# A change to a kernel

A Trainium2 kernel in raw Bass. Each change is traced through the code before it is run; then its result is given, and at the end why.

## The kernel

This version passes the check below. Parts that the changes do not touch are left out, as marked.

~~~python
from contextlib import ExitStack
import concourse.bass as bass
from concourse import mybir
F32 = mybir.dt.float32
BF16 = mybir.dt.bfloat16
F16 = mybir.dt.float16
I32 = mybir.dt.int32
ALU = mybir.AluOpType
ACT = mybir.ActivationFunctionType
AX = mybir.AxisListType
P = 128
D = 256
# ... lines 13 to 18 left out
GROUPS = 2
BY_SOURCE, BY_TARGET = 0, 1
# ... lines 21 to 32 left out
        self.last = n - (self.tiles - 1) * TILE
# ... lines 34 to 41 left out
        self.most_turns = max(2, -(-self.cols // 4))
# ... lines 43 to 45 left out
def over_tiles(eng, plan, lag, step, slots=2):
    turns = plan.tiles // slots
    def turn(i, fixed):
        for u in range(slots):
            def at(l):
                back, slot = divmod(u - l, slots)
                turn_of = i + back
                if fixed and not 0 <= turn_of * slots + slot < plan.tiles:
                    return None
                if slots == 2:
                    return turn_of, slot
                return turn_of * 2 + slot // 2, slot % 2, turn_of, slot
            step(at)
    head = lag // slots + 1
    for i in range(head):
        turn(i, True)
    last = turns if plan.tiles % slots else turns - 1
    with eng.Fori(head, last) as i:
        turn(i, False)
    for i in range(last, (plan.tiles - 1 + lag) // slots + 1):
        turn(i, True)
def over_columns(eng, turns, lag, step):
    assert lag < SLOTS
    def turn(i, first, after):
        for k in range(SLOTS if not after else lag):
            def at(l):
                back, slot = divmod(k - l, SLOTS)
                if (first and back < 0) or (after and back == 0):
# ... lines 74 to 77 left out
    with eng.Fori(1, turns) as i:
        turn(i, False, False)
    turn(turns, False, True)
def row_moments(v, dve, hold, x, stats, moments, stats_ready, moments_ready, i):
    for j in range(ROWS):
        last = v.bn_stats(stats[:, j, :], x[:, j, :])
    last.then_inc(stats_ready, 1)
    hold(dve, stats_ready, i + 1)
    for j in range(ROWS):
        last = v.bn_aggr(moments[:, j, :], stats[:, j, :])
    last.then_inc(moments_ready, 1)
def row_scales(v, dve, moments, std, rstd, shift, std_ready, rstd_ready, shift_ready, i):
    dve.wait_ge(std_ready, i + 1)
    v.reciprocal(rstd[:, :], std[:, :]).then_inc(rstd_ready, 1)
    dve.wait_ge(rstd_ready, i + 1)
    v.scalar_tensor_tensor(shift[:, :], moments[:, :, 0], -1.0, rstd[:, :], ALU.mult, ALU.mult).then_inc(shift_ready, 1)
def build(nc, x, src, dst, w1, b1, gamma, beta, w2, b2, w_gcn, b_gcn,
# ... lines 95 to 100 stand in the diff
    y_table = dram("y_table", [TAB, D])
    agg_table = dram("agg_table", [TAB + 2 * P, D])
    x1_table = dram("x1_table", [TAB, D])
# ... lines 104 to 106 left out
    with ExitStack() as ctx:
        def sb(name, shape, dt=F32, where=ctx):
            return where.enter_context(nc.sbuf_tensor(name, shape, dt))
        in_use = []
        def sem(name):
            in_use.append(nc.alloc_semaphore(name))
            return in_use[-1]
        def pool_dma_sem(name):
            return nc.alloc_semaphore(name)
        def end_part():
            with nc.Block() as block:
                @block.sync
                def _(sp):
# ... lines 120 to 127 left out
        spare = sb("spare", [P, 3])
        lane = sb("lane", [P, max(P, NT * ROWS)], F16)
# ... lines 130 to 138 left out
        b_agg = sb("b_agg", [P, D])
        eps_col = sb("eps_col", [P, 1])
        one_col = sb("one_col", [P, 1])
# ... lines 142 to 152 stand in the diff
        def hold(eng, s, value):
            eng.wait_ge(s, value)
# ... lines 155 to 169 stand in the diff
            wg_n = sb("wg_n", [P, KC, D], where=part)
            wg_t = sb("wg_t", [P, KC, D], where=part)
            w_qkv = sb("w_qkv", [P, KC, 3 * D], where=part)
            w_power = sb("w_power", [P, KC * 3 * D], I32, where=part)
# ... lines 174 to 177 left out
            edges = sb("edges", [P, 2, COLS], I32, where=part)
            work_i = sb("work_i", [P, 2, COLS], I32, where=part)
            place = sb("place", [P, COLS], I32, where=part)
            edges_f = sb("edges_f", [P, 2, COLS], where=part)
# ... lines 182 to 195 stand in the diff
            edges_loaded = sem("edges_loaded")
            const_ready = sem("const_ready")
            turned = sem("weights_turned")
            copied = sem("weights_copied")
            mixed = sem("weights_mixed")
            chain = sem("prep_chain")
            counted = sem("edges_counted")
            stocked = sem("edges_stocked")
# ... lines 204 to 211 stand in the diff
                @block.sync
                def _(sp):
                    def halves(w):
# ... lines 215 to 224 left out
                    with nc.allow_non_contiguous_dma(reason="a few hundred words, once"):
# ... lines 226 to 231 left out
                        for i, e in enumerate((src, dst)):
                            lo = full // 16 * 16
                            for a, b in ((0, lo), (lo, full)):
                                if a < b:
                                    sp.dma_start(edges[a:b, i, 0:per], e[a * per:b * per].rearrange("(p c) -> p c", c=per)).then_inc(edges_loaded, 16)
                                    n += 1
                            if rest:
                                sp.dma_start(edges[full:full + 1, i, 0:rest], e[full * per:plan.e].rearrange("(p c) -> p c", p=1)).then_inc(edges_loaded, 16)
# ... lines 240 to 246 left out
                def _(pool):
                    pool.iota(edges[:, :, :], [[0, 2 * COLS]], base=plan.n, channel_multiplier=1).then_inc(pads_ready, 1)
                    pool.iota(place[:, :], [[1, COLS]], base=0, channel_multiplier=0).then_inc(const_ready, 1)
                    for i, base in enumerate((plan.n, TAB, TAB + P)):
                        pool.iota(spare[:, i:i + 1], [[0, 1]], base=base, channel_multiplier=1,
# ... lines 252 to 259 left out
                    for m in (BY_SOURCE, BY_TARGET):
                        pool.memset(packed_i[m][:, :, :, :], 0).then_inc(const_ready, 1)
# ... lines 262 to 268 left out
                    pool.partition_all_reduce(w_peaks[:, :], w_peak[:, :], P, bass.bass_isa.ReduceOp.max).then_inc(w_peaks_ready, 1)
                    pool.wait_ge(counted, 2 * GROUPS)
                    pool.partition_all_reduce(most[:, :], counts[:, :], P, bass.bass_isa.ReduceOp.max).then_inc(most_ready, 1)
                @block.tensor
                def _(pe):
# ... lines 274 to 291 left out
                def _(act):
# ... lines 293 to 299 left out
                def _(dve):
                    done = [0]
                    def link(ins):
                        done[0] += 1
                        ins.then_inc(vchain, 1)
                        dve.wait_ge(vchain, done[0])
# ... lines 306 to 310 left out
                    link(v.tensor_scalar(w_power[:, :], w_flat.bitcast(I32), 0x7F800000, None, ALU.bitwise_and))
                    v.reduce_max(w_peak[:, :], w_power[:, :].bitcast(F32), axis=AX.X).then_inc(w_peak_ready, 1)
                    v.tensor_scalar(work_i[:, 0, :], edges[:, 1, :], 2, P - 1, ALU.logical_shift_right, ALU.bitwise_and)
                    link(v.tensor_scalar(work_i[:, 1, :], edges[:, 1, :], 9, 2, ALU.logical_shift_right, ALU.logical_shift_left))
                    link(v.tensor_copy(dst_lo[:, :], work_i[:, 0, :]))
                    v.tensor_copy(dst_hi[:, :], work_i[:, 1, :])
                    link(v.tensor_copy(edges_f[:, :, :], edges[:, :, :]))
# ... lines 318 to 324 stand in the diff
                    link(v.tensor_scalar(odd[:, :, 0, :], odd[:, :, 1, :], -1.0, 1.0, ALU.mult, ALU.add))
                    link(v.tensor_scalar(place[:, :], place[:, :], 16, 0x40000000, ALU.logical_shift_left, ALU.bitwise_or))
                    for i in range(2):
                        link(v.tensor_tensor(edges[:, i, :], edges[:, i, :], place[:, :], ALU.bitwise_or))
                    for m in (BY_SOURCE, BY_TARGET):
                        for g in range(GROUPS):
                            at = m * GROUPS + g
# ... lines 332 to 341 stand in the diff
                    link(v.tensor_scalar(w_flat, w_flat, w_scale[:, 0:1], None, ALU.mult))
                    link(v.tensor_copy(w_qkv_hi[:, :, :], w_qkv[:, :, :]))
# ... lines 344 to 370 stand in the diff
            xb = [sb(f"a_x{u}", [P, ROWS, D], where=part) for u in two]
            stats = [sb(f"a_stats{u}", [P, ROWS, 6], where=part) for u in two]
            moments = [sb(f"a_moments{u}", [P, ROWS, 2], where=part) for u in two]
# ... lines 374 to 381 left out
            hot_hi = [sb(f"hot_hi{w}", [P, third, NT * ROWS], F16, where=part) for w in two]
            hot_lo = [sb(f"hot_lo{w}", [P, third, 2, P], F16, where=part) for w in two]
            bn_stats = sb("bn_stats", [P, KC, NT * 6], where=part)
# ... lines 385 to 404 left out
            hist_ps = [part.enter_context(nc.psum_tensor(f"hist_ps{i}", [P, NT * ROWS], F32)) for i in two]
            with ExitStack() as inner, nc.Block() as block:
# ... lines 407 to 409 left out
                def _(sp):
                    def step(at):
                        if (here := at(0)) is None:
                            return
                        i, u = here
                        tile = i * 2 + u
                        sp.wait_ge(hn_ready[u], i)
                        if isinstance(tile, int) and tile == NT - 1:
                            rows = x[tile * TILE:plan.n, :].rearrange("(p r) d -> p (r d)", r=ROWS)
                            sp.dma_start(xb[u][0:plan.last_p, :, :].rearrange("p r d -> p (r d)"), rows).then_inc(x_loaded[u], 16)
                        else:
                            sp.dma_start(xb[u][:, :, :].rearrange("p r d -> p (r d)"), row_block(x, tile)).then_inc(x_loaded[u], 16)
                    over_tiles(sp, plan, 0, step)
                @block.gpsimd
                def _(pool):
                    pool.memset(zero[:, :], 0.0).then_inc(zero_ready, 1)
                    pool.wait_ge(zero_ready, 1)
                    def step(at):
                        if at(3) is None:
                            return
                        i, u = at(3)
                        tile = i * 2 + u
                        hold(pool, h1_ready[u], i + 1)
                        pool.dma_start(h1_table[bass.ds(tile * P, P), :], h1[u][:, :, :].rearrange("p k c -> p (k c)")).then_inc(h1_stored[u], 16)
                    over_tiles(pool, plan, 3, step)
                    for u in two:
                        pool.wait_ge(h1_stored[u], 16 * (NT // 2))
# ... lines 437 to 440 left out
                def _(act):
# ... lines 442 to 469 left out
                    over_tiles(act, plan, 3, step)
                @block.tensor
                def _(pe):
                    def step(at):
                        if at(1) is not None:
                            i, u = at(1)
                            tile = i * 2 + u
                            fixed = isinstance(tile, int)
                            for w in two:
                                pe.wait_ge(hot_ready[w], tile + 1)
                                for c in range(third):
                                    first = fixed and tile == 0 and w == 0 and c == 0
                                    end = fixed and tile == NT - 1 and w == 1 and c == third - 1
                                    for b in two:
                                        last = nc.tensor.matmul(hist_ps[b][:, :], hot_lo[w][:, c, b, :], hot_hi[w][:, c, :],
                                                                start=first, stop=end)
# ... lines 486 to 502 left out
                    over_tiles(pe, plan, 2, step)
                @block.vector
                def _(dve):
                    v = nc.vector
                    def one_hots(tile, w):
                        hold(dve, hot_used[w], tile)
                        for c in range(third):
# ... lines 510 to 517 stand in the diff
                            i, u = at(0)
                            tile = i * 2 + u
                            dve.wait_ge(x_loaded[u], 16 * i + 16)
                            dve.wait_ge(hn_ready[u], i)
                            row_moments(v, dve, hold, xb[u], stats[u], moments[u], stats_ready[u], moments_ready[u], i)
# ... lines 523 to 527 left out
                        if at(4) is not None:
                            i, u = at(4)
                            t2 = i * 2 + u
                            hold(dve, h1_ready[u], i + 1)
                            for oc in range(KC):
                                seen = h1[u][:, oc, :]
                                if isinstance(t2, int) and t2 == NT - 1:
                                    seen = seen.rearrange("p (j q) -> p j q", j=ROWS)[:, :, 0:plan.last_p]
                                last = v.bn_stats(bn_stats[:, oc, bass.ds(t2 * 6, 6)], seen)
                            last.then_inc(h1_counted[u], 1)
                    over_tiles(dve, plan, 4, step)
# ... lines 539 to 542 left out
            self_weight = sb("self_weight", [P, NT * ROWS], where=part)
            h1_loaded = [sem(f"b_h1_loaded{u}") for u in two]
            hb_ready = [sem(f"hb_ready{u}") for u in two]
            mix_product = [sem(f"mix_product{u}") for u in two]
            mix_ready = [sem(f"mix_ready{u}") for u in two]
            y_ready = [sem(f"y_ready{u}") for u in two]
# ... lines 549 to 554 stand in the diff
            with ExitStack() as inner, nc.Block() as block:
                mix_ps = [inner.enter_context(nc.psum_tensor(f"mix_ps{u}", [P, ROWS * D], F32)) for u in two]
                @block.sync
                def _(sp):
                    def step(at):
                        i, u = at(0)
                        sp.wait_ge(hb_ready[u], i)
                        sp.dma_start(h1[u][:, :, :].rearrange("p k c -> p (k c)"),
                                     h1_table[bass.ds((i * 2 + u) * P, P), :]).then_inc(h1_loaded[u], 16)
                    over_tiles(sp, plan, 0, step)
                @block.scalar
                def _(act):
# ... lines 567 to 570 left out
                    def step(at):
# ... lines 572 to 579 left out
                        if at(2) is not None:
                            i, u = at(2)
                            tile = i * 2 + u
                            hold(act, mix_ready[u], i + 1)
                            hold(act, agg_stored[u], 16 * i)
                            for j in range(ROWS):
                                last = nc.scalar.activation(agg_out[u][:, j, :], mix[u][:, j, :], ACT.Copy,
                                                            scale=self_weight[:, bass.ds(tile * ROWS + j, 1)])
                            last.then_inc(agg_ready[u], 1)
                    over_tiles(act, plan, 2, step)
                @block.tensor
                def _(pe):
                    def step(at):
                        i, u = at(0)
                        pe.wait_ge(hb_ready[u], i + 1)
                        pe.wait_ge(mix_ready[u], i)
                        for j in range(ROWS):
                            for kc in range(KC):
                                last = nc.tensor.matmul(mix_ps[u][:, j * D:(j + 1) * D], hb[u][:, kc, j * P:(j + 1) * P],
                                                        w_mix[:, kc, :], start=kc == 0, stop=kc == KC - 1)
                        last.then_inc(mix_product[u], 1)
                    over_tiles(pe, plan, 0, step)
                @block.vector
                def _(dve):
                    v = nc.vector
                    v.tensor_scalar(dinv[:, :], hist_ps[0][:, :], 1.0, None, ALU.add).then_inc(b_chain, 1)
# ... lines 606 to 612 left out
                    v.scalar_tensor_tensor(self_weight[:, :], n_self[:, :], 1.0, dinv[:, :], ALU.add, ALU.mult)
                    v.tensor_tensor(bn_scale[:, :], bn_scale[:, :], bn_in[:, 1, :], ALU.mult).then_inc(b_chain, 1)
                    dve.wait_ge(b_chain, 7)
                    v.scalar_tensor_tensor(bn_shift[:, :], bn_moments[:, :, 0], -1.0, bn_scale[:, :], ALU.mult, ALU.mult).then_inc(b_chain, 1)
                    dve.wait_ge(b_chain, 8)
                    v.tensor_tensor(bn_shift[:, :], bn_shift[:, :], bn_in[:, 2, :], ALU.add).then_inc(bn_ready, 1)
                    def step(at):
                        i, u = at(0)
                        tile = i * 2 + u
                        dve.wait_ge(mix_product[u], i + 1)
                        dve.wait_ge(agg_ready[u], i)
                        v.tensor_tensor(mix[u][:, :, :], mix_ps[u][:, :].rearrange("p (j d) -> p j d", j=ROWS),
                                        b_mix[:, :].unsqueeze(1).to_broadcast([P, ROWS, D]), ALU.add).then_inc(mix_ready[u], 1)
                        dve.wait_ge(mix_ready[u], i + 1)
                        dve.wait_ge(y_stored[u], 16 * i)
                        for j in range(ROWS):
# ... lines 629 to 635 stand in the diff
                        i, u = at(0)
                        tile = i * 2 + u
                        for ready, rows, table, stored in ((y_ready, y_out, y_table, y_stored),
                                                           (agg_ready, agg_out, agg_table, agg_stored)):
                            hold(pool, ready[u], i + 1)
                            pool.dma_start(row_block(table, tile), rows[u][:, :, :].rearrange("p r d -> p (r d)")).then_inc(stored[u], 16)
                    over_tiles(pool, plan, 0, step)
                    for u in two:
                        pool.wait_ge(y_stored[u], 16 * (NT // 2))
                        pool.wait_ge(agg_stored[u], 16 * (NT // 2))
        end_part()
        eight = range(SLOTS)
        def column_parts(name, key, where):
            return {
                "key": key,
                "ends": [sb(f"{name}_ends{k}", [P, 2], I32, where) for k in eight],
# ... lines 652 to 656 left out
                "goal": [sb(f"{name}_goal{k}", [P, 1], I32, where) for k in eight],
# ... lines 658 to 668 left out
        def wait_past(eng, s, value):
            if not isinstance(value, int) or value > 0:
                eng.wait_ge(s, value)
        def load_turns(eng, key):
            return eng.value_load(more_turns[0:1, key:key + 1], min_val=0, max_val=plan.most_turns - 2) + 2
        def stage_column(dve, c, column):
            i, k = column
            g, key = k % GROUPS, c["key"]
            at = bass.ds(i * (SLOTS // GROUPS) + k // GROUPS, 1)
            hold(dve, c["scattered"][k], i * 16)
            nc.vector.tensor_copy(c["ends"][k][:, :], packed_i[key][:, :, g, at].rearrange("p a o -> p (a o)"))
            nc.vector.tensor_copy(c["keys"][k][:, 0:1], packed_f[key][:, g, at])
            nc.vector.tensor_scalar(c["keys"][k][:, 1:2], packed_f[key][:, g, at], spare[:, 1 + k % 2:2 + k % 2], None,
# ... lines 682 to 688 left out
        def compare_keys(dve, c, column, write_same):
# ... lines 690 to 694 left out
            nc.vector.scalar_tensor_tensor(c["rank_of"][k % 2][:, :], across, keys[:, 0:1], earlier[:, :], ALU.is_equal, ALU.mult,
                                           accum_out=c["rank"][k][:, 0:1]).then_inc(c["ranked"], 1)
        def find_goals(act, c, column):
# ... lines 698 to 702 left out
            nc.scalar.activation(c["goal"][k][:, :], c["leads"][k][:, :], ACT.Identity, bias=spare[:, 1 + k % 2:2 + k % 2],
                                 scale=c["keys"][k][:, 1:2]).then_inc(c["goal_ready"], 1)
        def gather(rows, table, index):
            return nc.gpsimd.indirect_dma_start(out=rows, out_offset=None, in_=table,
                                                in_offset=bass.IndirectOffsetOnAxis(ap=index, axis=0))
        def scatter(table, index, rows, **how):
            return nc.gpsimd.indirect_dma_start(out=table, out_offset=bass.IndirectOffsetOnAxis(ap=index, axis=0),
                                                in_=rows, in_offset=None, **how)
        with ExitStack() as part, nc.Block() as block:
            c = column_parts("gcn", BY_TARGET, part)
            got = [sb(f"gcn_got{k}", [P, D], where=part) for k in eight]
            summed = [sb(f"gcn_summed{k}", [P, D], where=part) for k in eight]
            sum_ps = [part.enter_context(nc.psum_tensor(f"gcn_sum_ps{k}", [P, 512], F32)) for k in range(2)]
# ... lines 716 to 723 stand in the diff
            summed_ready = sem("gcn_summed_ready")
            @block.gpsimd
            def _(pool):
                turns = load_turns(pool, BY_TARGET)
                def step(at):
                    if (col := at(1)) is not None:
                        i, k = col
                        hold(pool, c["staged"], number(col))
                        gather(got[k][:, :], y_table, c["ends"][k][:, 0:1]).then_inc(gathered[k], 16)
                    if (col := at(4)) is not None:
                        i, k = col
                        hold(pool, summed_ready, number(col))
                        if (two_back := at(6)) is not None:
                            hold(pool, c["scattered"][two_back[1]], two_back[0] * 16 + 16)
                        hold(pool, c["goal_ready"], number(col))
                        scatter(agg_table, c["goal"][k][:, 0:1], summed[k][:, :], compute_op=ALU.add).then_inc(c["scattered"][k], 16)
                over_columns(pool, turns, 4, step)
                for k in eight:
                    hold(pool, c["scattered"][k], turns * 16)
            @block.vector
            def _(dve):
                turns = load_turns(dve, BY_TARGET)
                def write_same(across, key, k):
                    nc.vector.tensor_scalar(c["same"][k % 4][:, :], across, key, None, ALU.is_equal)
                def step(at):
                    if (col := at(0)) is not None:
                        stage_column(dve, c, col)
                    if (col := at(1)) is not None:
                        wait_past(dve, sum_ready, number(col) - 4)
                        compare_keys(dve, c, col, write_same)
                    if (col := at(0)) is not None and col[1] % 2 == 0:
# ... lines 755 to 761 stand in the diff
                    hold(dve, best_ready, i * 4 + (n + 1))
                    nc.vector.tensor_copy(packed_i[BY_SOURCE][:, end, g, bass.ds(i * 8, 8)], best[:, g, end, :].bitcast(I32))
                    nc.vector.match_replace(out=left, in_to_replace=best[:, g, end, :], in_values=left,
                                            imm_value=0.0).then_inc(replaced, 1)
                over_columns(dve, turns, 1, step)
                hold(dve, replaced, turns * 4)
                done = [0]
                def link(ins):
                    done[0] += 1
                    ins.then_inc(packing, 1)
                    dve.wait_ge(packing, done[0])
                finish_packing(nc.vector, link, BY_SOURCE, empty, nodes_f)
            @block.tensor
            def _(pe):
                turns = load_turns(pe, BY_TARGET)
                def step(at):
                    if (col := at(0)) is not None:
                        keys_across(pe, c, col)
                    if (col := at(3)) is not None:
                        i, k = col
                        pe.wait_ge(c["ranked"], number(col))
                        pe.wait_ge(gathered[k], i * 16 + 16)
                        wait_past(pe, summed_ready, number(col) - 2)
                        nc.tensor.matmul(sum_ps[k % 2][:, 0:D], c["same"][k % 4][:, :], got[k][:, :],
                                         start=True, stop=True).then_inc(sum_ready, 1)
                over_columns(pe, turns, 3, step)
            @block.scalar
            def _(act):
                turns = load_turns(act, BY_TARGET)
                def step(at):
                    if (col := at(2)) is not None:
                        i, k = col
                        act.wait_ge(sum_ready, number(col))
                        nc.scalar.activation(summed[k][:, :], sum_ps[k % 2][:, 0:D], ACT.Copy).then_inc(summed_ready, 1)
                    if (col := at(0)) is not None:
                        find_goals(act, c, col)
                over_columns(act, turns, 2, step)
        end_part()
        with ExitStack() as part, nc.Block() as block:
# ... lines 801 to 848 left out
            def _(sp):
                def step(at):
                    if at(0) is not None:
                        i, w = at(0)[2:]
                        tile = tile_of(at(0))
                        pair, u = at(0)[:2]
                        wait_past(sp, x1_ready[u], pair - 1)
# ... lines 856 to 878 left out
                for u in two:
                    sp.wait_ge(x1_stored[u], 16 * (NT // 2))
                    sp.wait_ge(qkv_stored[u], 32 * (NT // 2))
                    sp.wait_ge(acc_stored[u], 16 * (NT // 2))
            @block.gpsimd
            def _(pool):
                def step(at):
                    if at(2) is not None:
                        i, u, _, w = at(2)
# ... lines 888 to 891 left out
                        nc.gpsimd.tensor_tensor(x1[u][:, :, :], agg[w][:, :, :], xb[w][:, :, :], ALU.add).then_inc(x1_ready[u], 1)
                    if at(5) is not None:
# ... lines 894 to 897 left out
                        nc.gpsimd.tensor_tensor(qk[u][:, :, :], qb[u][:, :, 0, :], kv[u][:, :, 0, :], ALU.mult).then_inc(qk_ready, 1)
                    if at(1) is not None:
                        i, w = at(1)[2:]
                        hold(pool, loaded[w], i * 32 + 32)
                        nc.gpsimd.tensor_tensor(xb[w][:, :, :], xb[w][:, :, :], b_agg[:, :].unsqueeze(1).to_broadcast([P, ROWS, D]),
                                                ALU.add).then_inc(biased, 1)
                over_tiles(pool, plan, 5, step, slots=4)
            @block.scalar
            def _(act):
# ... lines 907 to 945 left out
            def _(pe):
# ... lines 947 to 972 left out
            def _(dve):
# ... lines 974 to 976 left out
                v.tensor_scalar(no_self[:, :], has_self[:, :], -1.0, -LOW, ALU.add, ALU.mult).then_inc(c_chain, 1)
                dve.wait_ge(c_chain, 2)
                v.tensor_scalar(has_self[:, :], has_self[:, :], SCALE, None, ALU.mult).then_inc(c_chain, 1)
                dve.wait_ge(c_chain, 3)
                def step(at):
                    if at(5) is not None:
                        i, u2 = at(5)[:2]
                        t2 = tile_of(at(5))
                        for n in range(3):
# ... lines 986 to 992 left out
                            v.scalar_tensor_tensor(goes, qkv_ps[n][:, :].rearrange("p (j d) -> p j d", j=ROWS), unscale[:, 0:1],
                                                   b_qkv[:, n * D:(n + 1) * D].unsqueeze(1).to_broadcast([P, ROWS, D]),
                                                   ALU.mult, ALU.add).then_inc(qkv_ready, 1)
# ... lines 996 to 1007 left out
                    if at(6) is not None:
# ... lines 1009 to 1014 left out
                        here = bass.ds(tile * ROWS, ROWS)
                        v.tensor_tensor(masked[u][:, :, :], raw[u][:, :, :], has_self[:, here].unsqueeze(2).to_broadcast([P, ROWS, H]),
                                        ALU.mult).then_inc(masked_ready, 1)
# ... lines 1018 to 1020 left out
                        v.tensor_tensor(acc[u][:, :, PEAKS:SUMS], masked[u][:, :, :], no_self[:, here].unsqueeze(2).to_broadcast([P, ROWS, H]),
                                        ALU.add).then_inc(peak_ready, 1)
# ... lines 1023 to 1028 left out
        with ExitStack() as part, nc.Block() as block:
# ... lines 1030 to 1059 left out
            def _(pool):
                turns = load_turns(pool, BY_SOURCE)
                def step(at):
                    if (col := at(6)) is not None:
                        i, k = col
                        hold(pool, row_ready, number(col))
                        hold(pool, c["goal_ready"], number(col))
                        scatter(acc_table, c["goal"][k][:, 0:1], row_new[k][:, :]).then_inc(c["scattered"][k], 16)
                    if (col := at(1)) is not None:
                        i, k = col
                        hold(pool, c["staged"], number(col))
                        gather(q_got[k][:, :], q_table, c["ends"][k][:, 0:1]).then_inc(qkv_gathered[k], 16)
                        gather(kv_got[k][:, :, :].rearrange("p n d -> p (n d)"), kv_table, c["ends"][k][:, 1:2]).then_inc(qkv_gathered[k], 16)
                    if (col := at(4)) is not None:
                        i, k = col
                        if (two_back := at(6)) is not None:
                            hold(pool, c["scattered"][two_back[1]], two_back[0] * 16 + 16)
                        gather(row_got[k][:, H:H + WIDE], acc_table, c["ends"][k][:, 0:1]).then_inc(row_gathered[k], 16)
# ... lines 1078 to 1081 left out
            def _(dve):
# ... lines 1083 to 1086 left out
                def step(at):
                    if at(0) is not None:
                        stage_column(dve, c, at(0))
                    if (col := at(5)) is not None:
# ... lines 1091 to 1099 left out
                        v.tensor_tensor(share[k][:, 0:D].rearrange("p (d h) -> p d h", h=H),
                                        kv_got[k][:, 1, :].rearrange("p (d h) -> p d h", h=H),
                                        share[k][:, D:D + H].unsqueeze(1).to_broadcast([P, DH, H]), ALU.mult).then_inc(share_ready, 1)
                        wait_past(dve, sum_ready, n - 2)
                        v.tensor_tensor(kept[k % 2][:, :].rearrange("p (d h) -> p d h", h=H),
                                        row_got[k][:, H + SUMS:H + WIDE].rearrange("p (d h) -> p d h", h=H),
                                        share[k][:, D + H:D + 2 * H].unsqueeze(1).to_broadcast([P, DH + 1, H]), ALU.mult).then_inc(kept_ready, 1)
# ... lines 1107 to 1110 left out
                    if (col := at(3)) is not None:
# ... lines 1112 to 1114 left out
                        v.scalar_tensor_tensor(qk[k % 2][:, :], q_got[k][:, :], SCALE, kv_got[k][:, 0, :], ALU.mult,
                                               ALU.mult).then_inc(qk_ready, 1)
# ... lines 1117 to 1124 left out
            def _(pe):
# ... lines 1126 to 1156 left out
            def _(act):
# ... lines 1158 to 1160 left out
                def step(at):
                    if (col := at(5)) is not None:
                        i, k = col
                        act.wait_ge(below_ready, number(col))
                        nc.scalar.activation(share[k][:, D:D + 2 * H], below[k][:, :, :].rearrange("p n h -> p (n h)"),
                                             ACT.Exp).then_inc(weight_ready, 1)
                    if (col := at(5)) is not None:
                        i, k = col
                        act.wait_ge(sum_ready, number(col))
                        nc.scalar.activation(row_new[k][:, SUMS:WIDE], sum_ps[k % 2][:, 0:D + H], ACT.Copy).then_inc(row_ready, 1)
                    if (col := at(2)) is not None:
                        i, k = col
                        act.wait_ge(c["ranked"], number(col))
                        wait_past(act, spread_ready, number(col) - 4)
                        nc.scalar.activation(differ[k % 4][:, :], c["same"][k % 4][:, :], ACT.Identity,
                                             bias=low_col[:, 0:1], scale=-LOW).then_inc(differ_ready, 1)
                        find_goals(act, c, col)
                over_columns(act, turns, 5, step)
        end_part()
        with ExitStack() as part, nc.Block() as block:
# ... lines 1181 to 1201 left out
            def _(sp):
                def step(at):
                    if at(0) is not None:
                        i, w = at(0)[2:]
                        tile = tile_of(at(0))
                        wait_past(sp, mean_ready, tile - 3)
                        sp.dma_start(acc[w][:, :, :].rearrange("p r w -> p (r w)"), row_block(acc_table, tile)).then_inc(loaded[w], 16)
                        wait_past(sp, result_ready, tile - 3)
                        sp.dma_start(x1[w][:, :, :].rearrange("p r d -> p (r d)"), row_block(x1_table, tile)).then_inc(x1_loaded[w], 16)
                    if at(4) is not None:
                        i, w = at(4)[2:]
                        tile = tile_of(at(4))
                        sp.wait_ge(result_ready, tile + 1)
                        if isinstance(tile, int) and tile == NT - 1:
                            sp.dma_start(out[tile * TILE:plan.n, :].rearrange("(p r) d -> p (r d)", r=ROWS),
                                         result[w][0:plan.last_p, :, :].rearrange("p r d -> p (r d)")).then_inc(result_stored[w], 16)
                        else:
                            sp.dma_start(row_block(out, tile), result[w][:, :, :].rearrange("p r d -> p (r d)")).then_inc(result_stored[w], 16)
                over_tiles(sp, plan, 4, step, slots=4)
                for w in four:
                    sp.wait_ge(result_stored[w], 16 * ((NT + 3 - w) // 4))
            @block.gpsimd
            def _(pool):
                def step(at):
                    if at(0) is None:
                        return
                    i, w = at(0)[2:]
                    hold(pool, x1_loaded[w], i * 16 + 16)
                    nc.gpsimd.tensor_tensor(x1[w][:, :, :], x1[w][:, :, :], b_out[:, :].unsqueeze(1).to_broadcast([P, ROWS, D]),
                                            ALU.add).then_inc(x1_biased, 1)
                over_tiles(pool, plan, 0, step, slots=4)
            @block.vector
            def _(dve):
                v = nc.vector
                def step(at):
                    if at(0) is not None:
                        _, u, i, w = at(0)
# ... lines 1239 to 1245 left out
                        v.tensor_tensor(mean[u][:, :, :].rearrange("p r (d h) -> p r d h", h=H),
                                        acc[w][:, :, SUMS:WEIGHTS].rearrange("p r (d h) -> p r d h", h=H),
                                        total[u][:, :, :].unsqueeze(2).to_broadcast([P, ROWS, DH, H]),
                                        ALU.mult).then_inc(mean_ready, 1)
                    if at(2) is not None:
                        _, u, i, w = at(2)
# ... lines 1252 to 1255 left out
                        v.tensor_tensor(result[w][:, :, :], out_ps[u][:, :].rearrange("p (r d) -> p r d", r=ROWS), x1[w][:, :, :],
                                        ALU.add).then_inc(result_ready, 1)
                over_tiles(dve, plan, 2, step, slots=4)
            @block.scalar
            def _(act):
                def step(at):
                    i, u = at(0)
                    tile = tile_of(at(0))
                    act.wait_ge(turned, tile + 1)
                    wait_past(act, product_ready, tile - 1)
                    for kc in range(KC):
                        last = nc.scalar.activation(ht[u][:, kc, :], turn_ps[u][:, kc * TILE:(kc + 1) * TILE], ACT.Copy)
                    last.then_inc(ht_ready, 1)
                over_tiles(act, plan, 0, step)
            @block.tensor
            def _(pe):
# ... lines 1272 to 1308 left out
~~~

## The check

Each version is built for the chip and then run in the instruction-level simulator with its race detector on. The run must end, and the outputs must be finite and agree with the reference within bounds. A version can fail by a data race, a semaphore race, a deadlock, NaN or inf, wrong values, a read of memory that it has not written, or a refusal by the build. The simulator fills memory that was never written with NaN and refuses most reads of bytes that still belong to an earlier tile.

## Change 1, to the kernel above

~~~diff
--- before.py
+++ after.py
@@ -95,6 +95,8 @@
           wq, bq, wk, bk, wv, bv, wo, bo, out):
     plan = Plan(x.shape[0], src.shape[0])
     NT, TAB, COLS, ROOM = plan.tiles, plan.table, plan.cols, plan.room
+    USED = 4 * plan.most_turns
+    BESIDE = NT // 2 - 1
     def dram(name, shape, dt=F32):
         return nc.dram_tensor(name, shape, dt, kind="Internal").ap()
     h1_table = dram("h1_table", [NT * P, KC * TILE])
@@ -142,11 +144,12 @@
         bn_in = sb("bn_in", [P, 3, KC])
         dst_lo = sb("dst_lo", [P, COLS])
         dst_hi = sb("dst_hi", [P, COLS])
-        is_self = sb("is_self", [P, COLS])
+        self_lo = sb("self_lo", [P, COLS])
         packed_i = [sb(f"packed_i{m}", [P, 2, GROUPS, ROOM[m]], I32) for m in (BY_SOURCE, BY_TARGET)]
-        packed_f = [sb(f"packed_f{m}", [P, GROUPS, ROOM[m]]) for m in (BY_SOURCE, BY_TARGET)]
-        stock = sb("stock", [P, GROUPS, 2, COLS])
+        packed_f = [sb(f"packed_f{m}", [P, GROUPS, USED]) for m in (BY_SOURCE, BY_TARGET)]
+        stock = sb("stock", [P, 2, GROUPS, 2, COLS])
         more_turns = sb("more_turns", [P, 2], I32)
+        rounds = sb("rounds", [P, 2], I32)
         dinv = sb("dinv", [P, NT * ROWS])
         n_self = sb("n_self", [P, NT * ROWS])
         held = nc.alloc_semaphore("held")
@@ -155,15 +158,14 @@
             if not isinstance(value, int):
                 eng.sem_inc(held, 1)
         def finish_packing(v, link, m, empty, nodes_f):
-            pi = packed_i[m][:, :, :, :].rearrange("p a g c -> p (a g c)")
-            link(v.tensor_copy(nodes_f[:, :], pi))
-            link(v.tensor_scalar(empty[:, :], nodes_f[:, :], 0.0, None, ALU.is_equal))
+            pi = packed_i[m][:, :, :, 0:USED].rearrange("p a g c -> p (a g) c")
+            link(v.tensor_scalar(empty[:, :, :], pi.bitcast(F32), 0.0, None, ALU.is_equal))
             link(v.tensor_scalar(pi, pi, 0xFFFF, None, ALU.bitwise_and))
-            link(v.tensor_copy(nodes_f[:, :], pi))
-            v.scalar_tensor_tensor(pi, empty[:, :], spare[:, 0:1], nodes_f[:, :], ALU.mult, ALU.add)
+            link(v.tensor_copy(nodes_f[:, :, :], pi))
+            v.scalar_tensor_tensor(pi, empty[:, :, :], spare[:, 0:1], nodes_f[:, :, :], ALU.mult, ALU.add)
             for g in range(GROUPS):
-                here = bass.ds((m * GROUPS + g) * ROOM[m], ROOM[m])
-                v.scalar_tensor_tensor(packed_f[m][:, g, :], empty[:, here], spare[:, 1 + g:2 + g], nodes_f[:, here], ALU.mult, ALU.add)
+                at = m * GROUPS + g
+                v.scalar_tensor_tensor(packed_f[m][:, g, :], empty[:, at, :], spare[:, 1 + g:2 + g], nodes_f[:, at, :], ALU.mult, ALU.add)
         with ExitStack() as part:
             w1_n = sb("w1_n", [P, KC, D], where=part)
             w2_n = sb("w2_n", [P, KC, D], where=part)
@@ -182,14 +184,11 @@
             odd = sb("odd", [P, 2, 2, COLS], where=part)
             apart = sb("apart", [P, COLS], where=part)
             member = sb("member", [P, COLS], where=part)
-            stock_t = sb("stock_t", [P, 2, COLS], where=part)
-            best = sb("best", [P, 2, 8], where=part)
             counts = sb("counts", [P, 2 * GROUPS], where=part)
             most = sb("most", [P, 2 * GROUPS], where=part)
-            most_i = sb("most_i", [P, 2 * GROUPS], I32, where=part)
+            rounds_f = sb("rounds_f", [P, 2], where=part)
             longest = sb("longest", [P, 2], where=part)
-            empty = sb("empty", [P, 2 * GROUPS * ROOM[BY_TARGET]], where=part)
-            nodes_f = sb("nodes_f", [P, 2 * GROUPS * ROOM[BY_TARGET]], where=part)
+            turns_f = sb("turns_f", [P, 2], where=part)
             ps = [part.enter_context(nc.psum_tensor(f"prep_ps{i}", [P, 512], F32)) for i in range(4)]
             loaded = sem("prep_loaded")
             pads_ready = sem("pads_ready")
@@ -204,8 +203,6 @@
             w_peak_ready = sem("w_peak_ready")
             w_peaks_ready = sem("w_peaks_ready")
             most_ready = sem("most_ready")
-            best_ready = [sem(f"best_ready{g}") for g in range(GROUPS)]
-            replaced = [sem(f"best_replaced{g}") for g in range(GROUPS)]
             vchain = sem("prep_vector_chain")
             n_loads = 16
             with nc.Block() as block:
@@ -318,7 +315,9 @@
                     link(v.tensor_scalar(work_i[:, 0, :], edges[:, 1, :], ROWS - 1, None, ALU.bitwise_and))
                     link(v.tensor_copy(member[:, :], work_i[:, 0, :]))
                     v.tensor_tensor(dst_hi[:, :], dst_hi[:, :], member[:, :], ALU.add)
-                    v.tensor_tensor(is_self[:, :], edges_f[:, 0, :], edges_f[:, 1, :], ALU.is_equal)
+                    link(v.tensor_tensor(self_lo[:, :], edges_f[:, 0, :], edges_f[:, 1, :], ALU.is_equal))
+                    link(v.scalar_tensor_tensor(self_lo[:, :], dst_lo[:, :], 1.0, self_lo[:, :], ALU.add, ALU.mult))
+                    v.tensor_scalar(self_lo[:, :], self_lo[:, :], -1.0, None, ALU.add)
                     link(v.tensor_tensor(apart[:, :], edges_f[:, 0, :], edges_f[:, 1, :], ALU.not_equal))
                     link(v.tensor_scalar(work_i[:, :, :], edges[:, :, :], 1, None, ALU.bitwise_and))
                     link(v.tensor_copy(odd[:, :, 1, :], work_i[:, :, :]))
@@ -332,10 +331,9 @@
                             link(v.tensor_tensor(member[:, :], apart[:, :], odd[:, m, g, :], ALU.mult))
                             v.reduce_sum(counts[:, at:at + 1], member[:, :], axis=AX.X).then_inc(counted, 1)
                             dve.wait_ge(counted, at + 1)
-                            if m == BY_SOURCE:
-                                for i in range(2):
-                                    v.tensor_tensor(stock[:, g, i, :], edges[:, i, :].bitcast(F32), member[:, :], ALU.mult).then_inc(stocked, 1)
-                                dve.wait_ge(stocked, 2 * g + 2)
+                            for i in range(2):
+                                v.tensor_tensor(stock[:, m, g, i, :], edges[:, i, :].bitcast(F32), member[:, :], ALU.mult).then_inc(stocked, 1)
+                            dve.wait_ge(stocked, 2 * at + 2)
                     dve.wait_ge(w_peaks_ready, 1)
                     link(v.tensor_scalar(unscale[:, :], w_peaks[:, :], 2.0 ** -100, 2.0 ** -13, ALU.max, ALU.mult))
                     link(v.reciprocal(w_scale[:, :], unscale[:, :]))
@@ -344,27 +342,18 @@
                     link(v.tensor_tensor(w_qkv_lo[:, :, :], w_qkv[:, :, :], w_qkv_hi[:, :, :], ALU.subtract))
                     dve.wait_ge(most_ready, 1)
                     link(v.tensor_scalar(most[:, :], most[:, :], 1.0, None, ALU.max))
-                    link(v.tensor_copy(most_i[:, :], most[:, :]))
                     link(v.reduce_max(longest[:, :], most[:, :].rearrange("p (m g) -> p m g", g=GROUPS), axis=AX.X))
-                    link(v.tensor_scalar(longest[:, :], longest[:, :], 8.0, -5.0, ALU.max, ALU.add))
-                    link(v.tensor_copy(more_turns[:, :], longest[:, :]))
+                    link(v.tensor_scalar(turns_f[:, :], longest[:, :], 8.0, -5.0, ALU.max, ALU.add))
+                    link(v.tensor_copy(more_turns[:, :], turns_f[:, :]))
                     link(v.tensor_scalar(more_turns[:, :], more_turns[:, :], 2, None, ALU.logical_shift_right))
-                    for g in range(GROUPS):
-                        link(v.tensor_tensor(member[:, :], apart[:, :], odd[:, BY_TARGET, g, :], ALU.mult))
-                        for i in range(2):
-                            link(v.tensor_tensor(stock_t[:, i, :], edges[:, i, :].bitcast(F32), member[:, :], ALU.mult))
-                        at = BY_TARGET * GROUPS + g
-                        length = dve.value_load(most_i[0:1, at:at + 1], min_val=1, max_val=COLS)
-                        with dve.Fori(0, length, 8) as c:
-                            for i in range(2):
-                                v.max(out=best[:, i, :], in_=stock_t[:, i, :]).then_inc(best_ready[g], 1)
-                            hold(dve, best_ready[g], c // 8 * 2 + 2)
-                            for i in range(2):
-                                v.tensor_copy(packed_i[BY_TARGET][:, i, g, bass.ds(c, 8)], best[:, i, :].bitcast(I32))
-                                v.match_replace(out=stock_t[:, i, :], in_to_replace=best[:, i, :], in_values=stock_t[:, i, :],
-                                                imm_value=0.0).then_inc(replaced[g], 1)
-                            hold(dve, replaced[g], c // 8 * 2 + 2)
-                    finish_packing(v, link, BY_TARGET, empty, nodes_f)
+                    v.tensor_scalar(rounds_f[:, 0:1], longest[:, BY_TARGET:BY_TARGET + 1], 7.0, None, ALU.add)
+                    link(v.tensor_scalar(rounds_f[:, 1:2], longest[:, BY_TARGET:BY_TARGET + 1], 7.0, None, ALU.add))
+                    link(v.tensor_copy(rounds[:, :], rounds_f[:, :]))
+                    link(v.tensor_scalar(rounds[:, :], rounds[:, :], 3, None, ALU.logical_shift_right))
+                    link(v.tensor_copy(rounds_f[:, :], rounds[:, :]))
+                    v.tensor_scalar(rounds_f[:, 0:1], rounds_f[:, 0:1], float(BESIDE), 2.0, ALU.min, ALU.max)
+                    link(v.tensor_scalar(rounds_f[:, 1:2], rounds_f[:, 1:2], float(-BESIDE), 1.0, ALU.add, ALU.max))
+                    link(v.tensor_copy(rounds[:, :], rounds_f[:, :]))
         end_part()
         with ExitStack() as part:
             two = range(2)
@@ -510,8 +499,7 @@
                             col = bass.ds(tile * HIST + (w * third + c), 1)
                             v.tensor_scalar(hot_hi[w][:, c, :], lane[:, 0:NT * ROWS], dst_hi[:, col], None, ALU.is_equal)
                             v.tensor_scalar(hot_lo[w][:, c, 0, :], lane[:, 0:P], dst_lo[:, col], None, ALU.is_equal)
-                            last = v.tensor_scalar(hot_lo[w][:, c, 1, :], lane[:, 0:P], dst_lo[:, col], is_self[:, col],
-                                                   ALU.is_equal, ALU.mult)
+                            last = v.tensor_scalar(hot_lo[w][:, c, 1, :], lane[:, 0:P], self_lo[:, col], None, ALU.is_equal)
                         last.then_inc(hot_ready[w], 1)
                     def step(at):
                         if at(0) is not None:
@@ -549,6 +537,12 @@
             agg_ready = [sem(f"agg_ready{u}") for u in two]
             y_stored = [pool_dma_sem(f"y_stored{u}") for u in two]
             agg_stored = [pool_dma_sem(f"agg_stored{u}") for u in two]
+            best = sb("mix_best", [P, GROUPS, 2, 8], where=part)
+            empty = sb("mix_empty", [P, 2 * GROUPS, USED], where=part)
+            nodes_f = sb("mix_nodes_f", [P, 2 * GROUPS, USED], where=part)
+            best_ready = sem("mix_best_ready")
+            replaced = sem("mix_best_replaced")
+            packing = sem("mix_packing_chain")
             bn_ready = sem("bn_ready")
             b_chain = sem("b_chain")
             roots_ready = sem("roots_ready")
@@ -629,7 +623,42 @@
                             last = v.tensor_scalar(y_out[u][:, j, :], mix[u][:, j, :],
                                                    dinv[:, bass.ds(tile * ROWS + j, 1)], None, ALU.mult)
                         last.then_inc(y_ready[u], 1)
-                    over_tiles(dve, plan, 0, step)
+                    def pack_by_target(i):
+                        for n in range(4):
+                            g, end = divmod(n, 2)
+                            left = stock[:, BY_TARGET, g, end, :]
+                            if not isinstance(i, int) or i * 4 + n > 0:
+                                hold(dve, replaced, i * 4 + n)
+                            v.max(out=best[:, g, end, :], in_=left).then_inc(best_ready, 1)
+                            hold(dve, best_ready, i * 4 + (n + 1))
+                            v.tensor_copy(packed_i[BY_TARGET][:, end, g, bass.ds(i * 8, 8)], best[:, g, end, :].bitcast(I32))
+                            v.match_replace(out=left, in_to_replace=best[:, g, end, :], in_values=left,
+                                            imm_value=0.0).then_inc(replaced, 1)
+                            if n == 1:
+                                yield
+                    def pair(i, rounds_too):
+                        packing_steps = pack_by_target(i) if rounds_too else None
+                        for u in two:
+                            step(lambda l: (i, u))
+                            if rounds_too:
+                                next(packing_steps, None)
+                    beside = dve.value_load(rounds[0:1, 0:1], min_val=2, max_val=BESIDE)
+                    after = dve.value_load(rounds[0:1, 1:2], min_val=1, max_val=max(2, -(-COLS // 8) - BESIDE))
+                    pair(0, True)
+                    with dve.Fori(1, beside) as i:
+                        pair(i, True)
+                    with dve.Fori(beside, NT // 2) as i:
+                        pair(i, False)
+                    with dve.Fori(0, after) as i:
+                        for _ in pack_by_target(i + BESIDE):
+                            pass
+                    hold(dve, replaced, (beside + after) * 4)
+                    done = [0]
+                    def link(ins):
+                        done[0] += 1
+                        ins.then_inc(packing, 1)
+                        dve.wait_ge(packing, done[0])
+                    finish_packing(v, link, BY_TARGET, empty, nodes_f)
                 @block.gpsimd
                 def _(pool):
                     def step(at):
@@ -716,8 +745,8 @@
             gathered = [pool_dma_sem(f"gcn_gathered{k}") for k in eight]
             sum_ready = sem("gcn_sum_ready")
             best = sb("gcn_best", [P, GROUPS, 2, 8], where=part)
-            empty = sb("gcn_empty", [P, 2 * GROUPS * ROOM[BY_SOURCE]], where=part)
-            nodes_f = sb("gcn_nodes_f", [P, 2 * GROUPS * ROOM[BY_SOURCE]], where=part)
+            empty = sb("gcn_empty", [P, 2 * GROUPS, USED], where=part)
+            nodes_f = sb("gcn_nodes_f", [P, 2 * GROUPS, USED], where=part)
             best_ready = sem("gcn_best_ready")
             replaced = sem("gcn_best_replaced")
             packing = sem("gcn_packing_chain")
@@ -755,7 +784,7 @@
                         pack_by_source(col[0], col[1] // 2)
                 def pack_by_source(i, n):
                     g, end = divmod(n, 2)
-                    left = stock[:, g, end, :]
+                    left = stock[:, BY_SOURCE, g, end, :]
                     if not isinstance(i, int) or i > 0:
                         hold(dve, replaced, i * 4 + (n - 3))
                     nc.vector.max(out=best[:, g, end, :], in_=left).then_inc(best_ready, 1)
~~~

### Trace

1. Inventory, in diff order.
- `USED = 4 * plan.most_turns` and `BESIDE = NT // 2 - 1` are new.
- `is_self` becomes `self_lo`. `packed_f` shrinks to `USED` columns. `stock` gains an axis for m. `rounds` is new.
- `finish_packing` works on `0:USED`, in three dimensions, and finds empties through a bitcast.
- Prep loses `stock_t`, `best`, `most_i`, `empty`, `nodes_f`, `best_ready` and `replaced`, and gains `rounds_f` and `turns_f`.
- Prep computes `self_lo`, fills `stock` for both m (semaphore `stocked`), computes `rounds`, and loses the by-target packing loop.
- `one_hots` compares with `self_lo`.
- The mix part gains `mix_best`, `mix_empty`, `mix_nodes_f` and three semaphores. Its Vector stream becomes `pair` loops plus `pack_by_target`.
- The gcn part resizes `empty` and `nodes_f` and indexes `stock[:, BY_SOURCE, ...]`.

2. `self_lo`. The linked compare gives 0 or 1. `(dst_lo + 1) * self_lo` then gives dst_lo+1 or 0, and the final add of -1.0 gives dst_lo or -1. `lane` serves as the partition number for `dst_lo`, so -1 should match nothing, although the fill of `lane` is left out. The old product `(lane == dst_lo) * is_self` has the same value. Each read-after-write goes through `link`. The last write is unlinked, but its reader is in the next part, after `end_part()`.

3. `stocked`. The pairs (m,g) run with at = 0, 1, 2, 3 and add two each. The waits `2 * at + 2` are 2, 4, 6, 8, equal to the totals. `member` is rewritten only after that wait, so both products have finished reading it. No printed line elsewhere waits on `stocked`.

4. `rounds`. `longest` is linked before `rounds_f` reads it. For a longest count of 200: 207, shifted right by 3, is 25, the ceiling of 200/8. Column 0 becomes max(min(25, BESIDE), 2) and column 1 becomes max(25 - BESIDE, 1). The unlinked column 0 writes touch other bytes than the linked column 1 writes; the copy that reads both follows the link on the later instruction of the Vector queue, which is strict FIFO, and that link waits for the later one's completion. `most` is at least 1, so the count is never zero. `turns_f` gives `more_turns` the old arithmetic.

5. Trips of the mix stream. NT is even, since the tail waits `16 * (NT // 2)` for both u. With BESIDE = 9 and rounds = 25: `pair(0, True)` packs round 0, `Fori(1, 9)` packs 1 to 8, `Fori(9, 10)` steps turn 9 without packing, and the last loop runs 16 trips for rounds 9 to 24. Turns 0 to 9 are each stepped once per u, so TensorE, ScalarE and the DMA queues see the same counts as before. Turn 0 keeps its integer waits, as `over_tiles` gave it.

6. The generator. The first `next` emits n = 0 and 1 and stops at the yield; the second emits n = 2 and 3 and ends, with `None` as the default. `step(lambda l: (i, u))` is called before each half, so nothing is dropped. The loop `for _ in pack_by_target(i + BESIDE)` exhausts it.

7. Semaphores, round 0: n = 0 does not wait; `max` makes `best_ready` 1 and the wait is 1; `match_replace` makes `replaced` 1; n = 1 waits for 1. Round 1, n = 0 waits `replaced` 4 and then `best_ready` 5, and exactly those increments precede it. Round 9 in the last loop waits for 36, which nine rounds supplied. The closing `(9 + 16) * 4` is 100, the full count. The copy out of `best` precedes the `match_replace` in the queue, and the next `max` into that slice comes a whole round later, after the `replaced` wait. The Trainium skill says that same-engine read-after-write needs a semaphore; here `max` to its readers has one, and `match_replace` to the next `max` has one.

8. Do the counts hold when rounds are fewer than BESIDE? Say 5 against 9: `beside` is 5, 20 increments exist, and the last loop's first wait is `(0 + 9) * 4` = 36. That would never be met. It needs a longest group below about 8·(BESIDE - 1). A group takes one parity of the partition's edges whose source and target differ (`apart`), about COLS/2 if there are no self edges, so rounds are then near e/2048, against about n/1024 for BESIDE if TILE is 512 (dst is shifted right by 9 for the tile). The stall needs roughly fewer than two non-self edges per node. The sizes are left out; nothing printed shows so sparse a graph, so this stays conditional.

9. Bounds. The largest packed column is 8·ceil(COLS/8) when the second argument of `max(2, ...)` governs, the old loop's extent. `stage_column` reads `packed_f` up to 4·(most_turns - 1) + 3 = USED - 1, so the shrink fits. `USED` is at least COLS, hence it covers every non-empty entry. `packed_i` is zeroed by GpSimd in prep before any of this.

10. `finish_packing`. Occupied words carry 0x40000000, so as floats they are at least 2.0; cleared words are +0.0. The empty mask is therefore exact without the conversion. `(a g)` merges because a steps GROUPS·ROOM and g steps ROOM. Slice `m * GROUPS + g` is the same end and group as the old flat offset. All mask and node reads follow links. Its wait `hold(dve, replaced, ...)` covers all packing writes, and the consumers sit in the next block, after `end_part()`.

11. Build matters. `dve.Fori(beside, NT // 2)` has a register start; the printed code shows register ends only, and the Trainium skill does not say. Space: the mix part takes two arrays of 16·USED bytes per partition and `stock` takes 16·COLS more, while prep and `packed_f` give some back. The total cannot be formed. The new Vector operands are SBUF-only, in supported dtypes.

12. Weighing. The riskiest new access is the last loop's use of `i + BESIDE` in waits and columns; `hold(dve, replaced, i * 4 + n)` matches the increments whenever rounds reach BESIDE, which an ordinary edge count gives. Remaining risks are a sparse graph (a hang) and the builder's view of the loop start or space. The forecast is a pass.

Verdict before the run: it passes the check (chance of passing: 77 in 100).

### Result

The version deadlocked.

~~~text
DeadlockException: Deadlock detected!
simulate(): machine quiescent with 5 timeline(s) still parked — deadlock:
  Core 0: DVE waits for an instruction of its own.
  The program has branches, so an instruction said to be still to come may never run.
  Core 0: DVE is stuck at I-1947 (EventSemaphore, just before kernel.py:632): mix_best_replaced (Sem164) is 60 and must be >= 192. DVE I-1960 (MatchReplace, kernel.py:635) would add 1, but comes 6 instructions after this wait, on the same engine; 3 more instructions would add to it.
  Core 0: PL is stuck at I-2096 (EventSemaphore): barrier_Pool_Activation_PE_DVE_SP_gather (Sem96) is 3 and must be >= 4. DVE I-2091 (Drain, just after kernel.py:168) would add 1, but comes 39 instructions after I-1947, where DVE is stuck; 32 more instructions would add to it.
  Core 0: SP is stuck at I-2094 (EventSemaphore, just before kernel.py:123): barrier_Pool_Activation_PE_DVE_SP_release (Sem97) is 0 and must be >= 1. PL I-2097 (EventSemaphore) would add 4, but comes 1 instruction after I-2096, where PL is stuck; 8 more instructions would add to it.
  Core 0: PE is stuck at I-2090 (EventSemaphore, just after kernel.py:592): barrier_Pool_Activation_PE_DVE_SP_release (Sem97) is 0 and must be >= 1. PL I-2097 (EventSemaphore) would add 4, but comes 1 instruction after I-2096, where PL is stuck; 8 more instructions would add to it.
  ... the rest is left out
~~~

## Trying a fix

Step 8 found it. DVE's wait for 192 on mix_best_replaced is (0 + BESIDE) * 4 with BESIDE = 48, while its 60 is beside * 4 with beside = 15. The last loop must continue from the runtime beside, as the closing (beside + after) * 4 already does.

~~~diff
--- before.py
+++ after.py
@@ -651,5 +651,5 @@
                         pair(i, False)
                     with dve.Fori(0, after) as i:
-                        for _ in pack_by_target(i + BESIDE):
+                        for _ in pack_by_target(i + beside):
                             pass
                     hold(dve, replaced, (beside + after) * 4)
~~~

The last loop now waits for 60 and makes its one round as round 15, leaving both counts at 64; the closing wait is also 64. With the stock exhausted that round stores zeros in columns 120 to 127, likely inside ROOM. At BESIDE rounds or more nothing changes. Risks are the builder's handling of a loop variable plus a loaded value, and a hidden fault in the later packing, which has not run yet. Chance of passing: 88 in 100.

The patched version passed the check.

The run confirms that the hang is gone and that `finish_packing`, not reached before, passes; the patched version was not run on a chip. The patch cures the fault and gives up nothing of the change. The "likely inside ROOM" of the forecast guesses at a left-out size, and a pass at one graph size does not settle it for others. By the same arithmetic, writing the loop as `dve.Fori(beside, beside + after)` and passing `i` would give the same waits and columns; that form was not run.

## Why change 1 failed

A wait may ask only for increments that come before it or that another engine can still supply; the code gives `replaced` to the Vector stream alone. The removed loop was safe at any length: each target, `c // 8 * 2 + 2`, counted from its own variable, after its own increments. A chip would hang too (not run); the Trainium skill's page on debugging hangs lists unsatisfiable semaphore waits as a cause.

The trace in hindsight. Step 8 asked the right question and worked out the exact failure (5 rounds against 9, a wait of 36 against 20). It then closed on "nothing printed shows so sparse a graph", and step 12 assumed that rounds reach BESIDE for "an ordinary edge count". Neither assumption was checked.

The sizes are not printed, but the change itself provides for the short case. `float(BESIDE), 2.0, ALU.min, ALU.max` lets `beside` fall to 2. `dve.Fori(beside, NT // 2)` would always make exactly one trip if rounds always reached BESIDE. The `1.0, ALU.add, ALU.max` clamp forces a last round even when none is left.

Steps 5 and 7 ran only 25 rounds against 9, where `beside` and `BESIDE` coincide. Step 9 did not consider the forced extra round, whose first column would have been `BESIDE * 8`; in the patched version it is `beside * 8`. Step 8's threshold is right: 15 rounds mean a longest group of 113 to 120 entries, below 8·(48 - 1) = 376.

To carry over. When a change splits a loop at a run-time trip count clamped by a constant, run both sides of the clamp by hand. Check that every semaphore target in the second loop counts the trips actually made, not the constant limit.
